# A change to a kernel

A Trainium2 kernel in Tile for eight cores. Each change is traced through the code before it is run; then its result is given, and at the end why.

## The reference

~~~python
import numpy as np
import jax
import jax.numpy as jnp
def _softmax(x, axis=-1):
    return jax.nn.softmax(x, axis=axis)
def _gelu(x):
    return jax.nn.gelu(x, approximate=True)
def _silu(x):
    return jax.nn.silu(x)
def _sigmoid(x):
    return jax.nn.sigmoid(x)
def _layernorm(x, axis=-1, eps=1e-05):
    m = jnp.mean(x, axis=axis, keepdims=True)
    v = jnp.var(x, axis=axis, keepdims=True)
    return (x - m) / jnp.sqrt(v + eps)
def _scatter_add(tgt, idx, src, axis=0):
    return tgt.at[idx].add(src)
def _segment_sum(src, seg, n):
    return jax.ops.segment_sum(src, seg, n)
kernel_name = 'mk_seq_preln_d1_jaxref_r8_d3fe8d'
def setup_float32(seed: int=0):
    np.random.seed(seed)
    _w = jnp.asarray
    def _L0_attn_setup():
        import jax, jax.numpy as jnp
        import numpy as np
        H = 8
        LN_EPS = 1e-05
        key = jax.random.key(0)
        ks = jax.random.split(key, 4)
        B, S, D = (4, 256, 128)
        x = jax.random.normal(ks[0], (B, S, D), dtype=jnp.float32)
        sc = 1.0 / np.sqrt(D)
        Wq = jax.random.normal(ks[1], (D, D), dtype=jnp.float32) * sc
        Wk = jax.random.normal(ks[2], (D, D), dtype=jnp.float32) * sc
        Wv = jax.random.normal(ks[3], (D, D * H), dtype=jnp.float32) * sc
        return {'x': x, 'Wq': Wq, 'bq': jnp.zeros((D,), jnp.float32), 'Wk': Wk, 'bk': jnp.zeros((D,), jnp.float32), 'Wv': Wv, 'bv': jnp.zeros((D * H,), jnp.float32), 'gamma': jnp.ones((D,), jnp.float32), 'beta': jnp.zeros((D,), jnp.float32)}
    _L0_attn_in = _L0_attn_setup()
    def _L0_ffn_setup():
        import jax, jax.numpy as jnp
        import numpy as np
        NUM_EXPERTS = 8
        TOP_K = 2
        D_MODEL = 128
        D_HID = 512
        BATCH, SEQ = (2, 256)
        key = jax.random.key(0)
        ks = jax.random.split(key, 5)
        s = 0.02
        return {'x': jax.random.normal(ks[0], (BATCH, SEQ, D_MODEL), dtype=jnp.float32), 'Wg': jax.random.normal(ks[1], (D_MODEL, NUM_EXPERTS), dtype=jnp.float32) * s, 'bg': jnp.zeros((NUM_EXPERTS,), dtype=jnp.float32), 'W0': jax.random.normal(ks[2], (NUM_EXPERTS, D_MODEL, D_HID), dtype=jnp.float32) * s, 'b0': jnp.zeros((NUM_EXPERTS, D_HID), dtype=jnp.float32), 'W1': jax.random.normal(ks[3], (NUM_EXPERTS, D_MODEL, D_HID), dtype=jnp.float32) * s, 'b1': jnp.zeros((NUM_EXPERTS, D_HID), dtype=jnp.float32), 'W2': jax.random.normal(ks[4], (NUM_EXPERTS, D_HID, D_MODEL), dtype=jnp.float32) * s, 'b2': jnp.zeros((NUM_EXPERTS, D_MODEL), dtype=jnp.float32)}
    _L0_ffn_in = _L0_ffn_setup()
    _d = {'L0_attn_x': _L0_attn_in['x'], 'L0_attn_Wq': _L0_attn_in['Wq'], 'L0_attn_bq': _L0_attn_in['bq'], 'L0_attn_Wk': _L0_attn_in['Wk'], 'L0_attn_bk': _L0_attn_in['bk'], 'L0_attn_Wv': _L0_attn_in['Wv'], 'L0_attn_bv': _L0_attn_in['bv'], 'L0_attn_gamma': _L0_attn_in['gamma'], 'L0_attn_beta': _L0_attn_in['beta'], 'L0_ffn_Wg': _L0_ffn_in['Wg'], 'L0_ffn_bg': _L0_ffn_in['bg'], 'L0_ffn_W0': _L0_ffn_in['W0'], 'L0_ffn_b0': _L0_ffn_in['b0'], 'L0_ffn_W1': _L0_ffn_in['W1'], 'L0_ffn_b1': _L0_ffn_in['b1'], 'L0_ffn_W2': _L0_ffn_in['W2'], 'L0_ffn_b2': _L0_ffn_in['b2']}
    _x0 = _d['L0_attn_x']
    _d['L0_attn_x'] = jax.random.normal(jax.random.fold_in(jax.random.key(0), 1), (2, 2048, 128), dtype=_x0.dtype)
    del _x0
    return _d
def reference_float32(L0_attn_x, L0_attn_Wq, L0_attn_bq, L0_attn_Wk, L0_attn_bk, L0_attn_Wv, L0_attn_bv, L0_attn_gamma, L0_attn_beta, L0_ffn_Wg, L0_ffn_bg, L0_ffn_W0, L0_ffn_b0, L0_ffn_W1, L0_ffn_b1, L0_ffn_W2, L0_ffn_b2):
    def _L0_attn_ref(x, Wq, bq, Wk, bk, Wv, bv, gamma, beta):
        import jax, jax.numpy as jnp
        import numpy as np
        H = 8
        LN_EPS = 1e-05
        B, S, D = x.shape
        dk = D // H
        mu = jnp.mean(x, axis=-1, keepdims=True)
        var = jnp.mean(jnp.square(x - mu), axis=-1, keepdims=True)
        xn = (x - mu) * jax.lax.rsqrt(var + LN_EPS) * gamma + beta
        q = (xn @ Wq + bq).reshape(B, S, H, dk).transpose(0, 2, 1, 3)
        k = (xn @ Wk + bk).reshape(B, S, H, dk).transpose(0, 2, 1, 3)
        v = (xn @ Wv + bv).reshape(B, S, H, D).transpose(0, 2, 1, 3)
        scores = jnp.einsum('bhsd,bhtd->bhst', q, k) / jnp.sqrt(jnp.asarray(dk, x.dtype))
        p = jax.nn.softmax(scores, axis=-1)
        att = jnp.einsum('bhst,bhtd->bhsd', p, v)
        out = att.reshape(S, B, D, H).sum(axis=-1).reshape(B, S, D)
        return out
    def _L0_ffn_ref(x, Wg, bg, W0, b0, W1, b1, W2, b2):
        import jax, jax.numpy as jnp
        import numpy as np
        NUM_EXPERTS = 8
        TOP_K = 2
        D_MODEL = 128
        D_HID = 512
        BATCH, SEQ = (2, 256)
        n, s, d = x.shape
        gate_logits = x @ Wg + bg
        top_vals, top_idx = jax.lax.top_k(gate_logits, TOP_K)
        w = jax.nn.softmax(top_vals, axis=-1)
        combine = jnp.sum(jax.nn.one_hot(top_idx, NUM_EXPERTS, dtype=x.dtype) * w[..., None], axis=-2)
        xf = x.reshape(n * s, d)
        h = jnp.einsum('td,edh->eth', xf, W0) + b0[:, None, :]
        g = jax.nn.silu(jnp.einsum('td,edh->eth', xf, W1) + b1[:, None, :])
        y = jnp.einsum('eth,ehd->etd', h * g, W2) + b2[:, None, :]
        out = jnp.einsum('te,etd->td', combine.reshape(n * s, NUM_EXPERTS), y)
        return out.reshape(n, s, d)
    x = L0_attn_x
    x = x + _L0_attn_ref(_layernorm(x, axis=-1), L0_attn_Wq, L0_attn_bq, L0_attn_Wk, L0_attn_bk, L0_attn_Wv, L0_attn_bv, L0_attn_gamma, L0_attn_beta)
    x = x + _L0_ffn_ref(_layernorm(x, axis=-1), L0_ffn_Wg, L0_ffn_bg, L0_ffn_W0, L0_ffn_b0, L0_ffn_W1, L0_ffn_b1, L0_ffn_W2, L0_ffn_b2)
    return x
_drawn_inputs = setup_float32
def setup_float32(seed=0):
    import zlib
    import numpy as np
    out = dict(_drawn_inputs(seed))
    spreads = {'L0_attn_bq': (0.0, 0.1),
     'L0_attn_bk': (0.0, 2.0),
     'L0_attn_bv': (0.0, 0.1),
     'L0_attn_gamma': (1.0, 0.2),
     'L0_attn_beta': (0.0, 0.1),
     'L0_ffn_bg': (0.0, 0.1),
     'L0_ffn_b0': (0.0, 0.8),
     'L0_ffn_b1': (0.0, 0.8),
     'L0_ffn_b2': (0.0, 0.493)}
    factors = {'L0_ffn_W0': 6.904, 'L0_ffn_W1': 6.964, 'L0_ffn_W2': 6.312}
    for name, (base, spread) in spreads.items():
        noise = np.random.default_rng([zlib.crc32(name.encode()), seed]).standard_normal(out[name].shape)
        drawn = base * np.exp(spread * noise) if base else spread * noise
        out[name] = jnp.asarray(drawn.astype(out[name].dtype))
    for name, factor in factors.items():
        out[name] = (out[name] * factor).astype(out[name].dtype)
    return out
def setup_inputs():
    return {k: jnp.asarray(v).astype(jnp.bfloat16) for k, v in setup_float32(0).items()}
def reference(**inputs):
    out = reference_float32(**{k: v.astype(jnp.float32) for k, v in inputs.items()})
    return jax.tree.map(lambda v: v.astype(jnp.bfloat16), out)
~~~

## The kernel

This version passes the check below. Parts that the changes do not touch are left out, as marked.

~~~python
import numpy as np
import concourse.bass as bass
import concourse.tile as tile
from concourse import mybir
from concourse.masks import make_identity
F32 = mybir.dt.float32
BF16 = mybir.dt.bfloat16
F16 = mybir.dt.float16
U32 = mybir.dt.uint32
AF = mybir.ActivationFunctionType
OP = mybir.AluOpType
AX = mybir.AxisListType
EPS = 1e-5
SHIFT = 7.0
def input_shard_spec():
    hp = ("core_b", "hbm")
    return {
        "L0_attn_x": ("core_a", None, None),
        "L0_attn_Wq": (None, hp),
        "L0_attn_bq": (hp,),
        "L0_attn_Wk": (None, hp),
        "L0_attn_bk": (hp,),
        "L0_attn_Wv": (None, hp),
        "L0_attn_bv": (hp,),
    }
def kernel(tc, ins, outs):
    nc = tc.nc
    x = ins["L0_attn_x"]
    out = outs[0]
    pe, dve, act, pool, sp = nc.tensor, nc.vector, nc.scalar, nc.gpsimd, nc.sync
    import contextlib
    with contextlib.ExitStack() as st:
        cst = st.enter_context(tc.sbuf_pool(name="cst", bufs=1))
        wrk = st.enter_context(tc.sbuf_pool(name="wrk", bufs=2))
        slw = st.enter_context(tc.sbuf_pool(name="slw", bufs=1))
        ppool = st.enter_context(tc.sbuf_pool(name="pp", bufs=8))
        psS = st.enter_context(tc.psum_pool(name="psS", bufs=2))
        psP = st.enter_context(tc.psum_pool(name="psP", bufs=1))
        xt = cst.tile([128, 16, 128], BF16, name="xt")
        xsrc = x[0].rearrange("(p n) d -> p n d", n=16)
        wk = cst.tile([128, 32], BF16, name="wk")
        wq = cst.tile([128, 32], BF16, name="wq")
        wv = cst.tile([128, 256], BF16, name="wv")
        gba = cst.tile([128, 1], BF16, name="gba")
        gbb = cst.tile([128, 1], BF16, name="gbb")
        bqr = cst.tile([1, 32], BF16, name="bqr")
        bvr = cst.tile([8, 32], BF16, name="bvr")
        xr = cst.tile([128, 2, 2, 128], BF16, name="xr")
        sp.dma_start(out=xt[:, 0:4, :], in_=xsrc[:, 0:4, :])
        sp.dma_start(out=gba[:], in_=ins["L0_attn_gamma"][:].rearrange("(p o) -> p o", o=1))
        sp.dma_start(out=wk[:], in_=ins["L0_attn_Wk"][:, :])
        sp.dma_start(out=wq[:], in_=ins["L0_attn_Wq"][:, :])
        sp.dma_start(out=xt[:, 4:8, :], in_=xsrc[:, 4:8, :])
        sp.dma_start(out=gbb[:], in_=ins["L0_attn_beta"][:].rearrange("(p o) -> p o", o=1))
        sp.dma_start(out=bqr[:], in_=ins["L0_attn_bq"][:].rearrange("(o c) -> o c", o=1))
        sp.dma_start(out=wv[:], in_=ins["L0_attn_Wv"][:, :])
        sp.dma_start(out=xt[:, 8:12, :], in_=xsrc[:, 8:12, :])
        sp.dma_start(out=xt[:, 12:16, :], in_=xsrc[:, 12:16, :])
        sp.dma_start(out=bvr[:], in_=ins["L0_attn_bv"][:].rearrange("(c k) -> k c", k=8))
        pid = sp.partition_id()
        xrows = x[0][bass.ds((pid % 4) * 512, 512), :]
        w1s = cst.tile([128, 8, 512], BF16, name="w1s")
        w0s = cst.tile([128, 8, 512], BF16, name="w0s")
        w2s = cst.tile([128, 8, 4, 128], BF16, name="w2s")
        w1b = cst.tile([128, 8, 512], BF16, name="w1b")
        w0b = cst.tile([128, 8, 512], BF16, name="w0b")
        W0, W1, W2 = ins["L0_ffn_W0"], ins["L0_ffn_W1"], ins["L0_ffn_W2"]
        wg = cst.tile([128, 8], BF16, name="wg")
        wgb = cst.tile([128, 8], BF16, name="wgb")
        b2 = cst.tile([8, 128], BF16, name="b2")
        for k in range(2):
            es = slice(4 * k, 4 * k + 4)
            for ws, wb, W in ((w1s, w1b, W1), (w0s, w0b, W0)):
                sp.dma_start(out=ws[0:127, es], in_=W[es, 0:127, :].rearrange("e d h -> d e h"))
                sp.dma_start(out=wb[0:127, es], in_=W[es, 127:128, :].rearrange("e o h -> o e h").broadcast_to([127, 4, 512]))
            if k == 0:
                sp.dma_start(out=w1s[127:128, :, :], in_=ins["L0_ffn_b1"][:, :].unsqueeze(0))
                sp.dma_start(out=w0s[127:128, :, :], in_=ins["L0_ffn_b0"][:, :].unsqueeze(0))
                sp.dma_start(out=xr[:], in_=xrows.rearrange("(h p u) d -> p h u d", h=2, u=2))
                sp.dma_start(out=wg[0:127], in_=ins["L0_ffn_Wg"][0:127, :])
                dve.memset(wgb[:], 0.0)
                sp.dma_start(out=wgb[0:127], in_=ins["L0_ffn_Wg"][127:128, :].broadcast_to([127, 8]))
                sp.dma_start(out=wg[127:128], in_=ins["L0_ffn_bg"][:].unsqueeze(0))
                sp.dma_start(out=b2[:], in_=ins["L0_ffn_b2"][:, :])
        for k in range(2):
            es = slice(4 * k, 4 * k + 4)
            sp.dma_start(out=w2s[:, es], in_=W2[es, :, :].rearrange("e (j p) d -> p e j d", p=128))
        scr = cst.tile([128, 1], F32, name="scr")
        zz = cst.tile([128, 512], BF16, name="zz")
        idb = cst.tile([128, 128], BF16, name="idb")
        idf = cst.tile([128, 128], F32, name="idf")
        amat = cst.tile([128, 128], F32, name="amat")
        gw = cst.tile([128, 128], F32, name="gw")
        wvf = cst.tile([128, 32], F32, name="wvf")
        gv = cst.tile([128, 32], F32, name="gv")
        ones1 = cst.tile([8, 128], BF16, name="ones1")
        oneb = cst.tile([1, 1], BF16, name="oneb")
        mhalf = cst.tile([128, 8], F32, name="mhalf")
        ebase = cst.tile([128, 1], F32, name="ebase")
        mone = cst.tile([128, 1], F32, name="mone")
        vall = cst.tile([128, 16, 2, 17], F16, name="vall")
        sgn = cst.tile([128, 2], F32, name="sgn")
        iota = cst.tile([128, 8], F32, name="iota")
        res01 = cst.tile([128, 2, 128], BF16, name="res01")
        res2 = cst.tile([128, 128], BF16, name="res2")
        res3 = cst.tile([128, 128], BF16, name="res3")
        res = [res01[:, 0], res01[:, 1], res2[:], res3[:]]
        okt = [cst.tile([128, 8], BF16, name=f"okt{k}") for k in range(2)]
        gd1 = cst.tile([128, 8], BF16, name="gd1")
        gd2 = cst.tile([128, 8], BF16, name="gd2")
        onec = cst.tile([128, 1], BF16, name="onec")
        idh = cst.tile([128, 128], F16, name="idh")
        kT = cst.tile([128, 2048], BF16, name="kT")
        qT = [cst.tile([128, 2048], BF16, name=f"qT{h}") for h in range(2)]
        xff = [cst.tile([128, 128], F32, name=f"xff{u}") for u in range(4)]
        ET = mybir.EngineType
# ... lines 117 to 119 left out
        dve.memset(scr[:], 1.0)
        act.activation(scr[:], scr[:], AF.Exp)
        dve.memset(zz[:], 0.0)
        def warm(n, tag):
            wm = psP.tile([128, 512], F32, name="wm", tag=tag)
            for _ in range(n):
                pe.matmul(wm[:], zz[:, 0:128], zz[:], start=True, stop=True)
        warm(2, "y")
        warm(2, "h")
        dve.memset(gw[:, 32:96], 0.0)
        dve.tensor_copy(idf[:], idb[:])
        dve.tensor_scalar(amat[:], idf[:], 1.0 / 128.0, None, OP.subtract)
        KPAD = float(np.array([0x3F803F80], dtype=np.uint32).view(np.float32)[0])
        assert -4.0 * SHIFT / 32.0 == -0.875
        QPAD = float(np.array([0xBF60BF60], dtype=np.uint32).view(np.float32)[0])
        def pad(t, c0, c1, v):
            pool.memset(t[96:128, c0 * 512 : c1 * 512].bitcast(F32), v)
        pad(kT, 0, 1, KPAD)
        pad(qT[0], 0, 1, QPAD)
        pool.memset(oneb[:], 1.0)
        pool.memset(mhalf[:], -0.5)
# ... lines 141 to 143 left out
        pool.memset(ebase[:], 2.718281828459045)
        pad(qT[0], 1, 2, QPAD)
        pad(kT, 1, 4, KPAD)
        for e in range(8):
            pool.memset(iota[:, e : e + 1], float(e))
# ... lines 149 to 156 left out
        gbf = cst.tile([128, 2], F32, name="gbf")
        wh = cst.tile([128, 3, 96], BF16, name="wh")
        wvh = cst.tile([128, 32], BF16, name="wvh")
        wvl = cst.tile([128, 32], BF16, name="wvl")
        wr3 = cst.tile([128, 2, 96], BF16, name="wr3")
        bq3 = cst.tile([1, 2, 96], BF16, name="bq3")
        wl = cst.tile([128, 3, 96], BF16, name="wl")
        qb = cst.tile([128, 2], F32, name="qb")
        bvb = cst.tile([128, 32], F32, name="bvb")
        xrb = cst.tile([128, 2, 2, 128], F32, name="xrb")
        xT = cst.tile([128, 2048], BF16, name="xT")
        Rb = cst.tile([96, 2048], F32, name="Rb")
        stt_ = cst.tile([128, 16, 6], F32, name="bnst")
        mv = cst.tile([128, 16, 2], F32, name="mv")
        vv = cst.tile([128, 16], F32, name="vv")
        rr = cst.tile([128, 16], F32, name="rr")
        wps = {}
        def prep_w1():
            dve.tensor_copy(gbf[:, 0:1], gba[:])
            dve.tensor_scalar(gw[:, 0:32], wk[:], gbf[:, 0:1], None, OP.mult)
            dve.tensor_scalar(gw[:, 32:128].rearrange("p (h c) -> p h c", c=48)[:, :, 0:16], wq[:].rearrange("p (h c) -> p h c", h=2), gbf[:, 0:1], None, OP.mult)
            wps["k"] = psP.tile([128, 128], F32, name="wps", tag="pv")
            pe.matmul(wps["k"][:, 0:96], amat[:], gw[:, 0:96], start=True, stop=True)
            rep = wps["k"][:, 0:96].rearrange("p (a c) -> p a c", a=3).unsqueeze(2).broadcast_to([128, 3, 3, 32])
            act.copy(wh[:].rearrange("p a (r c) -> p a r c", r=3), rep)
        def prep_w2():
            rep = wps["k"][:, 0:96].rearrange("p (a c) -> p a c", a=3).unsqueeze(2).broadcast_to([128, 3, 3, 32])
            dve.tensor_tensor(wl[:].rearrange("p a (r c) -> p a r c", r=3), rep, wh[:].rearrange("p a (r c) -> p a r c", r=3), OP.subtract)
        def prep_qb():
            pool.memset(wr3[:], 0.0)
            pool.memset(bq3[:], 0.0)
            for h in range(2):
                hs = slice(h * 16, h * 16 + 16)
                pool.tensor_copy(wr3[:, h].rearrange("p (r c) -> p r c", r=3)[:, :, hs], wq[:, hs].unsqueeze(1).broadcast_to([128, 3, 16]))
                pool.tensor_copy(bq3[:, h].rearrange("p (r c) -> p r c", r=3)[:, :, hs], bqr[:, hs].unsqueeze(1).broadcast_to([1, 3, 16]))
        def qb_mm():
            t = psP.tile([128, 2], F32, name="qbp", tag="pv")
            wps["q"] = t
            for h in range(2):
                pe.matmul(t[0:96, h : h + 1], wr3[:, h, :], gbb[:],
                          start=(h == 0), stop=False, skip_group_check=True)
                pe.matmul(t[0:96, h : h + 1], bq3[:, h, :], oneb[:],
                          start=False, stop=(h == 1), skip_group_check=True)
        def prep_qb2():
            dve.tensor_copy(qb[0:96, :], wps["q"][0:96, :])
        def prep_v():
            dve.tensor_copy(gbf[:, 1:2], gbb[:])
            dve.tensor_reduce(wvf[:], wv[:].rearrange("p (c k) -> p c k", k=8), AX.X, OP.add)
            dve.tensor_scalar(gv[:], wvf[:], gbf[:, 0:1], None, OP.mult)
            t = psP.tile([128, 32], F32, name="wvp", tag="pv")
            wps["v"] = t
            pe.matmul(t[:], amat[:], gv[:], start=True, stop=True)
        def prep_v2():
            t = wps["v"]
            dve.tensor_copy(wvh[:], t[:])
            dve.tensor_tensor(wvl[:], t[:], wvh[:], OP.subtract)
        def prep_bv2():
            t = psP.tile([128, 32], F32, name="bvp", tag="g")
            wps["b"] = t
            pe.matmul(t[:], gbf[:, 1:2].broadcast_to([128, 128]), wvf[:], start=True, stop=False)
            pe.matmul(t[:], ones1[:], bvr[:], start=False, stop=True)
        def prep_bv4():
            dve.tensor_copy(bvb[:], wps["b"][:])
        def prep_bv3():
            for h in range(2):
                pool.tensor_tensor(
                    xrb[:, h].rearrange("p u (a b) -> p (u a) b", b=16), xr[:, h].rearrange("p u (a b) -> p (u a) b", b=16),
                    bvb[:, h * 16 : h * 16 + 16].unsqueeze(1).broadcast_to([128, 16, 16]), OP.add)
        def stats(c, now=True):
            ns = range(4 * c, 4 * c + 4)
            cs = slice(4 * c, 4 * c + 4)
            for n in ns:
                dve.bn_stats(stt_[:, n, :], xt[:, n, :])
            for n in ns:
                dve.bn_aggr(mv[:, n, :], stt_[:, n, :])
            dve.tensor_scalar(vv[:, cs], mv[:, cs, 1], 1.0 + EPS, EPS * EPS, OP.mult, OP.add)
            if now:
                rpow(c)
        def stats_a(c):
            for n in range(4 * c, 4 * c + 4):
                dve.bn_stats(stt_[:, n, :], xt[:, n, :])
        def stats_b(c):
            cs = slice(4 * c, 4 * c + 4)
            for n in range(4 * c, 4 * c + 4):
                dve.bn_aggr(mv[:, n, :], stt_[:, n, :])
            dve.tensor_scalar(vv[:, cs], mv[:, cs, 1], 1.0 + EPS, EPS * EPS, OP.mult, OP.add)
        def rpow(c):
            cs = slice(4 * c, 4 * c + 4)
            pool.tensor_tensor(rr[:, cs], vv[:, cs], mhalf[:, 0:4], OP.pow)
        PT = {}
        def trans(c, eng, tag):
            th = psP.tile([128, 512], BF16, name="th", tag=tag)
            for k in range(4):
                pe.transpose(th[:, k * 128 : k * 128 + 128], xt[:, 4 * c + k, :], idb[:])
            eng(xT[:, c * 512 : c * 512 + 512], th[:])
        def rbc_mm(c, tag="h"):
            rp = psP.tile([128, 512], F32, name="rp", tag=tag)
            PT[("r", c)] = rp
            for k in range(4):
                n = 4 * c + k
                pe.transpose(rp[0:96, k * 128 : k * 128 + 128], rr[:, n : n + 1].broadcast_to([128, 96]), idf[:])
        def rbc_ev(c, eng):
            eng(Rb[:, c * 512 : c * 512 + 512], PT.pop(("r", c))[0:96, :])
        def rbc(c, eng):
            rbc_mm(c)
            rbc_ev(c, eng)
        def proj_mm(j, c, ps):
            sl = slice(c * 512, c * 512 + 512)
            pe.matmul(ps[0:96, :], wh[:, j, :], xT[:, sl], start=True, stop=False)
            pe.matmul(ps[0:96, :], wl[:, j, :], xT[:, sl], start=False, stop=True)
        def proj_tmp(c, ps):
            tmp = wrk.tile([96, 512], F32, name="ptmp", tag="ptmp", bufs=3)
            dve.tensor_tensor(tmp[:], ps[0:96, :], Rb[:, c * 512 : c * 512 + 512], OP.mult)
            return tmp
        def proj_hi(j, c, tmp, eng):
            sl = slice(c * 512, c * 512 + 512)
            if j == 0:
                (act.copy if eng is act else eng.tensor_copy)(kT[0:96, sl], tmp[:])
            elif eng is act:
                act.activation(qT[j - 1][0:96, sl], tmp[:], AF.Identity, bias=qb[0:96, j - 1 : j])
            else:
                eng.tensor_scalar(qT[j - 1][0:96, sl], tmp[:], qb[0:96, j - 1 : j], None, OP.add)
        def proj_lo(j, c, tmp, eng):
            sl = slice(c * 512, c * 512 + 512)
            if j == 0:
                eng.tensor_tensor(kT[64:96, sl], tmp[64:96, :], kT[64:96, sl], OP.subtract)
            else:
                dst = qT[j - 1][32:64, sl]
                eng.scalar_tensor_tensor(dst, tmp[32:64, :], qb[32:64, j - 1 : j], dst, OP.add, OP.subtract)
        def proj_a(j, c, tag):
            ps = psP.tile([128, 512], F32, name="pj", tag=tag)
            proj_mm(j, c, ps)
            PT[(j, c)] = proj_tmp(c, ps)
        def proj_a1(j, c, tag):
            ps = psP.tile([128, 512], F32, name="pj", tag=tag)
            PT[(j, c)] = ps
            pe.matmul(ps[0:96, :], wh[:, j, :], xT[:, c * 512 : c * 512 + 512], start=True, stop=False)
        def proj_a2(j, c):
            ps = PT[(j, c)]
            pe.matmul(ps[0:96, :], wl[:, j, :], xT[:, c * 512 : c * 512 + 512], start=False, stop=True)
            PT[(j, c)] = proj_tmp(c, ps)
        def proj_b(j, c, hi, lo):
            tmp = PT.pop((j, c))
            proj_hi(j, c, tmp, hi)
            proj_lo(j, c, tmp, lo)
        def proj_b1(j, c):
            proj_hi(j, c, PT[(j, c)], dve)
        def proj_b2(j, c):
            proj_lo(j, c, PT[(j, c)], dve)
        def proj_all(j, c, tag, hi, lo):
            ps = psP.tile([128, 512], F32, name="pj", tag=tag)
            proj_mm(j, c, ps)
            tmp = proj_tmp(c, ps)
            proj_hi(j, c, tmp, hi)
            proj_lo(j, c, tmp, lo)
        def vproj(c, tag):
            vp = psP.tile([128, 8, 32], F32, name="vp", tag=tag)
            PT[("v", c)] = vp
            for k in range(8):
                n = 8 * c + k
                tsl = slice(n * 128, n * 128 + 128)
                pe.matmul(vp[:, k, :], xT[:, tsl], wvh[:], start=(k == 0), stop=False, skip_group_check=True)
                pe.matmul(vp[:, k, :], xT[:, tsl], wvl[:], start=False, stop=(k == 7), skip_group_check=True)
        def vproj_b(c):
            cs = slice(8 * c, 8 * c + 8)
            vp = PT.pop(("v", c))
            dve.tensor_tensor(vall[:, cs, :, 0:16], vp[:].rearrange("p k (h c) -> p k h c", h=2),
                              rr[:, cs].unsqueeze(2).unsqueeze(3).broadcast_to([128, 8, 2, 16]), OP.mult)
        wgf = cst.tile([128, 8], F32, name="wgf")
        b2h = cst.tile([8, 128], BF16, name="b2h")
        b2f = cst.tile([8, 128], BF16, name="b2f")
        def prep_expert(e):
            for ws, wb in ((w1s, w1b), (w0s, w0b)):
                pool.tensor_tensor(ws[0:127, e, :], ws[0:127, e, :], wb[0:127, e, :], OP.subtract)
        def prep_gate():
            pool.tensor_tensor(wgf[:], wg[:], wgb[:], OP.subtract)
            pool.tensor_scalar(b2f[:], b2[:], 2.0, None, OP.mult)
            pool.tensor_scalar(b2h[:], b2[:], 0.5, None, OP.mult)
        P_ = {}
        S_ = {}
        PV = {}
        ST = {}
        def qk(un, st, keep=0):
            hl, u = un // 2, un % 2
            s = psS.tile([128, 1024], F32, name="S", tag="S")
            if keep:
                pe.matmul(s[:, 0:keep], kT[:, 0:128], qT[0][:, 0:keep], start=True, stop=True)
            for k, (i, c) in enumerate(st):
                o = u * 1024 + c * 512
                pe.matmul(s[:, k * 512 : k * 512 + 512], kT[:, i * 128 : i * 128 + 128], qT[hl][:, o : o + 512], start=True, stop=True)
            S_[(un, tuple(st))] = s
        def ex(un, st):
            s = S_.pop((un, tuple(st)))
            p = ppool.tile([128, 1024], F16, name="p", tag="p")
            act.activation(p[:], s[:], AF.Exp, scale=0.25)
            P_[(un, tuple(st))] = p
        def pvs(un, st, stop=False):
            hl = un // 2
            first = un not in PV
            if first:
                PV[un] = psP.tile([128, 8, 17], F32, name="pvt", tag="pv")
            pv = PV[un]
            p = P_.pop((un, tuple(st)))
            for k, (i, c) in enumerate(st):
                for m in range(4):
                    pe.matmul(pv[:, c * 4 + m, :], p[:, k * 512 + m * 128 : k * 512 + m * 128 + 128], vall[:, i, hl, :],
                              start=(first and k == 0 and m == 0), stop=stop, skip_group_check=True)
        def pre_a(un):
            hl, u = un // 2, un % 2
            pv = PV.pop(un)
            rec = wrk.tile([128, 8], F32, name="rec")
            dve.reciprocal(rec[:], pv[:, :, 16])
            x1 = wrk.tile([128, 128], F32, name="x1")
            x1v = x1[:].rearrange("p (a b) -> p a b", a=8)
            dve.tensor_tensor(x1v, pv[:, :, 0:16], rec[:].unsqueeze(2).broadcast_to([128, 8, 16]), OP.mult)
            ST[un] = dict(x1=x1, rec=rec, silu=un == 3)
        def check(un):
            rec = ST[un]["rec"]
            pool.tensor_scalar(gd1[:], rec[:], 1.6e-5, None, OP.is_gt)
            pool.tensor_scalar(gd2[:], rec[:], 16.0, None, OP.is_lt)
            pool.tensor_tensor(gd1[:], gd1[:], gd2[:], OP.mult)
            pool.tensor_tensor(okt[0][:], okt[0][:], gd1[:], OP.mult)
        FL = {}
        def verdict(k, tag):
            v = psP.tile([1, 1], F32, name="vd", tag=tag)
            for j in range(8):
                pe.matmul(v[:], onec[:], okt[k][:, j : j + 1], start=(j == 0), stop=(j == 7))
            FL["v"] = v
        def verdict2(k):
            fi = cst.tile([1, 1], mybir.dt.int32, name=f"vi{k}")
            dve.tensor_scalar(fi[:], FL["v"][:], 1023.5, None, OP.is_lt)
            FL[k] = fi
        def flag(k):
            return nc.values_load_multi_w_load_instructions(FL[k][0:1, 0:1], min_val=0, max_val=1, bass_reorder=False)[1][0]
        def slow_att(un):
            hl, u = un // 2, un % 2
            pv = psP.tile([128, 8, 17], F32, name="pvt", tag="pv")
            PV[un] = pv
            for m in range(8):
                qs = qT[hl][:, u * 1024 + m * 128 : u * 1024 + m * 128 + 128]
                mx = wrk.tile([128, 4], F32, name="mx")
                def score(c):
                    sc = psP.tile([128, 512], F32, name="sc", tag="gh"[c % 2])
                    pe.matmul(sc[:], qs, kT[:, c * 512 : c * 512 + 512], start=True, stop=True)
                    return sc
                for c in range(4):
                    dve.tensor_reduce(mx[:, c : c + 1], score(c)[:], AX.X, OP.max)
                nm = wrk.tile([128, 1], F32, name="nm")
                dve.tensor_reduce(nm[:], mx[:], AX.X, OP.max)
                dve.tensor_scalar(nm[:], nm[:], -0.25, None, OP.mult)
                for c in range(4):
                    p = wrk.tile([128, 512], F16, name="p2")
                    act.activation(p[:], score(c)[:], AF.Exp, scale=0.25, bias=nm[:])
                    pt = psP.tile([128, 512], F16, name="pt", tag="y")
                    for j in range(4):
                        pe.transpose(pt[:, j * 128 : j * 128 + 128], p[:, j * 128 : j * 128 + 128], idh[:])
                    ps = wrk.tile([128, 512], F16, name="ps")
                    dve.tensor_copy(ps[:], pt[:])
                    for j in range(4):
                        i = c * 4 + j
                        pe.matmul(pv[:, m, :], ps[:, j * 128 : j * 128 + 128], vall[:, i, hl, :],
                                  start=(m == 0 and i == 0), stop=(m == 7 and i == 15), skip_group_check=True)
        slow_ = False
        def slow(un):
            nonlocal wrk, slow_
# ... lines 422 to 434 left out
            rs_ = slw.tile([128, 128], BF16, name="rs_")
# ... lines 436 to 445 left out
        def pre_a2(un):
            hl, u = un // 2, un % 2
            x1 = ST[un]["x1"]
            (pool if un in (1, 2) else dve).tensor_tensor(x1[:], x1[:], xrb[:, hl, u, :], OP.add)
        def pre_a3(un):
            x1 = ST[un]["x1"]
            bs = wrk.tile([128, 6], F32, name="bs")
            m2 = wrk.tile([128, 2], F32, name="m2")
            dve.bn_stats(bs[:], x1[:])
            dve.bn_aggr(m2[:], bs[:])
            ve = wrk.tile([128, 1], F32, name="ve")
            (pool if un in (1, 2) else dve).tensor_scalar(ve[:], m2[:, 1:2], EPS, None, OP.add)
            rs = wrk.tile([128, 1], F32, name="rs")
            pool.tensor_tensor(rs[:], ve[:], mhalf[:, 0:1], OP.pow)
            ST[un].update(m2=m2, rs=rs)
        def pre_b(un):
            d = ST[un]
            xn = xff[un]
            (pool if un in (1, 2) else dve).tensor_scalar(xn[:, 0:127], d["x1"][:, 0:127], d["m2"][:, 0:1], d["rs"][:], OP.subtract, OP.mult)
        def pre_c(un, tag="y", between=None):
            d = ST[un]
            xn = xff[un]
            tp = psP.tile([128, 128], F32, name="tp", tag=tag)
            pe.transpose(tp[:], xn[:], idf[:])
            xTb = wrk.tile([128, 128], BF16, name="xTb")
            xTf = wrk.tile([128, 128], F32, name="xTf")
            dve.tensor_copy(xTb[:], tp[:])
            if between:
                between()
            dve.tensor_copy(xTf[:], tp[:])
            d["xTb"], d["xTf"] = xTb, xTf
        def gate_a(un, tag="y"):
            gate_a1(un, tag)
            gate_a2(un)
            gate_a3(un)
            gate_a4(un)
        def gate_a1(un, tag):
            d = ST[un]
            lg = psP.tile([128, 8], F32, name="lg", tag=tag)
            pe.matmul(lg[:], d["xTf"][:], wgf[:], start=True, stop=True)
            d["lg"] = lg
        def gate_a2(un):
            d = ST[un]
            lg = d["lg"]
            lgs = wrk.tile([128, 8], F32, name="lgs")
            dve.tensor_copy(lgs[:], lg[:])
            d["lgs"] = lgs
        def gate_a3(un):
            d = ST[un]
            d["m8"] = wrk.tile([128, 8], F32, name="m8")
            dve.max(d["m8"][:], d["lgs"][:])
        def gate_a4(un):
            d = ST[un]
            d["i8"] = wrk.tile([128, 8], U32, name="i8")
            dve.max_index(d["i8"][:], d["m8"][:], d["lgs"][:])
        def gate_b(un):
            d = ST[un]
            m8, i8 = d["m8"], d["i8"]
            df = wrk.tile([128, 1], F32, name="df")
            pool.tensor_tensor(df[:], m8[:, 1:2], m8[:, 0:1], OP.subtract)
            e_ = wrk.tile([128, 1], F32, name="ex")
            pool.tensor_tensor(e_[:], ebase[:], df[:], OP.pow)
            idx = wrk.tile([128, 2], F32, name="idx")
            pool.tensor_copy(idx[:], i8[:, 0:2])
            sm = wrk.tile([128, 1], F32, name="sm")
            pool.tensor_scalar(sm[:], e_[:], 1.0, 1.0 if d["silu"] else 2.0, OP.add, OP.mult)
            w1 = wrk.tile([128, 1], F32, name="w1")
            pool.tensor_tensor(w1[:], sm[:], mone[:], OP.pow)
            w2 = wrk.tile([128, 1], F32, name="w2")
            pool.tensor_tensor(w2[:], w1[:], e_[:], OP.mult)
            c1 = wrk.tile([128, 8], F32, name="c1")
            cc = wrk.tile([128, 8], F32, name="cc")
            pool.tensor_scalar(c1[:], iota[:], idx[:, 0:1], w1[:], OP.is_equal, OP.mult)
            pool.tensor_scalar(cc[:], iota[:], idx[:, 1:2], w2[:], OP.is_equal, OP.mult)
            pool.tensor_tensor(cc[:], cc[:], c1[:], OP.add)
            ccb = wrk.tile([128, 8], BF16, name="ccb")
            pool.tensor_copy(ccb[:], cc[:])
            d["cc"], d["ccb"] = cc, ccb
        def gate_b0(un):
            d = ST[un]
            df = wrk.tile([128, 1], F32, name="df")
            dve.tensor_tensor(df[:], d["m8"][:, 1:2], d["m8"][:, 0:1], OP.subtract)
            d["df"] = df
        def gate_b1(un):
            d = ST[un]
            th = wrk.tile([128, 1], F32, name="thd")
            act.activation(th[:], d["df"][:], AF.Tanh, scale=0.5)
            d["th"] = th
        def gate_b2(un):
            d = ST[un]
            oh = wrk.tile([128, 2, 8], F32, name="oh")
            dve.tensor_tensor(oh[:], iota[:].unsqueeze(1).broadcast_to([128, 2, 8]), d["i8"][:, 0:2].unsqueeze(2).broadcast_to([128, 2, 8]), OP.is_equal)
            oa = wrk.tile([128, 8], F32, name="oa")
            ob = wrk.tile([128, 8], F32, name="ob")
            dve.tensor_tensor(ob[:], oh[:, 1], oh[:, 0], OP.subtract)
            dve.tensor_tensor(oa[:], oh[:, 0], oh[:, 1], OP.add)
            cc = wrk.tile([128, 8], F32, name="cc")
            ccb = wrk.tile([128, 8], BF16, name="ccb")
            dve.scalar_tensor_tensor(ccb[:], ob[:], d["th"][:], oa[:], OP.mult, OP.add)
            dve.scalar_tensor_tensor(cc[:], ob[:], d["th"][:], oa[:], OP.mult, OP.add)
            d["cc"], d["ccb"] = cc, ccb
        def gate_c(un, tag="y"):
            d = ST[un]
            ct = psP.tile([8, 128], BF16, name="ct", tag=tag)
            pe.transpose(ct[:], d["ccb"][:], idb[:])
            cts = wrk.tile([8, 128], BF16, name="cts")
            d["cts"], d["ct"] = cts, ct
            if un != 3 or slow_:
                gate_c2(un)
        def gate_c2(un):
            d = ST[un]
            dve.tensor_copy(d["cts"][:], d["ct"][:])
        def gate_d(un, tag="y"):
            d = ST[un]
            bp = psP.tile([128, 128], F32, name="bp", tag=tag)
            pe.matmul(bp[:], d["cts"][:], (b2 if d["silu"] else b2f)[:], start=True, stop=True)
            d["bp"] = bp
            if un != 3 or slow_:
                gate_d2(un)
        def gate_d2(un):
            d = ST[un]
            dve.tensor_tensor(d["x1"][:], d["x1"][:], d["bp"][:], OP.add)
        def ffn_upg(un, e, big=False):
            d = ST[un]
            if big:
                gh = psS.tile([128, 1024], F32, name="S", tag="S")
                g, h = gh[:, 0:512], gh[:, 512:1024]
            else:
                g = psP.tile([128, 512], F32, name="g", tag="g")[:]
                h = psP.tile([128, 512], F32, name="h", tag="h")[:]
            d[("gh", e)] = (g, h)
            for j in range(4):
                pe.matmul(g[:, j * 128 : j * 128 + 128], w1s[:, e, j * 128 : j * 128 + 128], d["xTb"][:], start=(j == 0), stop=(j == 3), skip_group_check=True)
        def ffn_uph(un, e, xs=None):
            d = ST[un]
            xs = d["xTb"][:] if xs is None else xs
            h = d[("gh", e)][1]
            for j in range(4):
                pe.matmul(h[:, j * 128 : j * 128 + 128], w0s[:, e, j * 128 : j * 128 + 128], xs, start=(j == 0), stop=(j == 3), skip_group_check=True)
        def ffn_nl(un, e, between=None):
            d = ST[un]
            g, h = d.pop(("gh", e))
            if d["silu"] or un == 2 and e >= 5:
                f = 2.0 if not d["silu"] else 1.0 if slow_ else 0.5
                sl = wrk.tile([128, 512], BF16, name="sl", bufs=8)
                act.activation(sl[:], g, AF.Silu)
                if between:
                    between()
                if e in (1, 2, 4, 5, 6, 7) and (un, e) != (2, 5) or f == 2.0 and e != 5:
                    hc = wrk.tile([128, 512], BF16, name="hc", bufs=6)
                    act.activation(hc[:], h, AF.Copy, scale=f)
                    h = hc[:]
                d[("s", e)] = (sl, h)
            else:
                t = wrk.tile([128, 512], F32, name="t")
                act.activation(t[:], g, AF.Tanh, scale=0.5)
                s = wrk.tile([128, 512], F32, name="s")
                dve.scalar_tensor_tensor(s[:], t[:], 1.0, g, OP.add, OP.mult)
                d[("s", e)] = (s, h)
        def ffn_nl_a(un, e):
            d = ST[un]
            g, h = d.pop(("gh", e))
            sl = wrk.tile([128, 512], BF16, name="sl", bufs=8)
            act.activation(sl[:], g, AF.Silu)
            d[("s", e)] = (sl, h)
            d[("gh", e)] = (g, h)
        def ffn_nl_b(un, e):
            d = ST[un]
            d.pop(("gh", e))
            sl, h = d[("s", e)]
            hc = wrk.tile([128, 512], BF16, name="hc", bufs=6)
            act.activation(hc[:], h, AF.Copy, scale=0.5)
            d[("s", e)] = (sl, hc[:])
        def ffn_nl2(un, e):
            d = ST[un]
            s, h = d.pop(("s", e))
            uu = wrk.tile([128, 512], BF16, name="uu", bufs=4)
            if not slow_ and (un, e) in ((2, 5), (3, 0), (3, 3)):
                dve.scalar_tensor_tensor(uu[:], s[:], 2.0 if un == 2 else 0.5, h, OP.mult, OP.mult)
            else:
                dve.tensor_tensor(uu[:], s[:], h, OP.mult)
            d[("u", e)] = uu
        def ffn_down(un, e, tag="y"):
            d = ST[un]
            uu = d.pop(("u", e))
            y = psP.tile([128, 128], F32, name="yt", tag=tag) if tag else psS.tile([128, 1024], F32, name="S", tag="S")[:, 0:128]
            for j in range(4):
                pe.matmul(y[:, :], uu[:, j * 128 : j * 128 + 128], w2s[:, e, j, :], start=(j == 0), stop=(j == 3))
            d[("y", e)] = y
        def ffn_acc(un, e):
            d = ST[un]
            y = d.pop(("y", e))
            acc = d["x1"]
            if e == 7:
                if "res" not in d:
                    d["res"] = res[un]
                acc = d["res"]
            dve.scalar_tensor_tensor(acc if e == 7 and acc is res[un] else acc[:], y[:, :], d["cc"][:, e : e + 1], d["x1"][:], OP.mult, OP.add)
        outr = out[:, :, :].rearrange("b s d -> (b s) d").rearrange("(r h p u) d -> h p r (u d)", r=8, h=2, u=2)
        def send(id, src, n, dst):
            evt = cst.tile([128, 8, n], BF16, name=f"ev{id}")
            with tc.collective(replica_groups=[list(range(8))], shared_outs=[evt[:]], sems=1) as cc:
                (recv,) = cc.sems
                cc.remote_dma_broadcast_einops(evt[:], src, remote_sem=recv, repeat="R p f -> S p R f")
                cc.wait_inc(recv, 16, acquire=[evt[:]])
            sp.dma_start(out=dst, in_=evt[:])
        acp, dcp = act.copy, dve.tensor_copy
        A = [[(0, 0), (1, 0)], [(2, 0), (3, 0)], [(0, 1), (1, 1)], [(2, 1), (3, 1)]]
        F = [[(i, 0), (i, 1)] for i in range(16)]
        trans(0, acp, "g")
        stats(0)
        warm(3, "h")
        prep_w1()
        trans(1, acp, "y")
        prep_qb()
        rbc(0, acp)
        stats(1)
        prep_w2()
        k0 = psS.tile([128, 1024], F32, name="S", tag="S")
        q0 = psS.tile([128, 1024], F32, name="S", tag="S")
        proj_mm(0, 0, k0[:, 0:512])
        proj_mm(1, 0, q0[:, 0:512])
        qb_mm()
        rbc_mm(1)
        warm(4, "y")
        tk = proj_tmp(0, k0[:, 0:512])
        tq = proj_tmp(0, q0[:, 0:512])
        proj_hi(0, 0, tk, act)
        prep_qb2()
        stats_a(2)
        proj_hi(1, 0, tq, act)
        pad(qT[0], 2, 4, QPAD)
        proj_lo(0, 0, tk, pool)
        rbc_ev(1, acp)
        proj_lo(1, 0, tq, dve)
        stats_b(2)
        rpow(2)
        trans(2, acp, "g")
        trans(3, acp, "pv")
        p1 = psP.tile([128, 512], F32, name="pj", tag="y")
        proj_mm(1, 1, p1)
        qk(0, A[0])
        ex(0, A[0])
        p2 = psP.tile([128, 512], F32, name="pj", tag="h")
        proj_mm(0, 1, p2)
        qk(0, A[1])
        tq = proj_tmp(1, p1)
        pad(qT[1], 0, 4, QPAD)
        proj_hi(1, 1, tq, dve)
        tk = proj_tmp(1, p2)
        proj_lo(1, 1, tq, dve)
        rbc_mm(2, "g")
        p1 = psP.tile([128, 512], F32, name="pj", tag="y")
        proj_mm(0, 2, p1)
        rbc_ev(2, acp)
        ex(0, A[1])
        proj_hi(0, 1, tk, dve)
        proj_lo(0, 1, tk, pool)
        qk(0, A[2])
        ex(0, A[2])
        p2 = psP.tile([128, 512], F32, name="pj", tag="h")
        proj_mm(0, 3, p2)
        qk(0, A[3])
        ex(0, A[3])
        stats_a(3)
        stats_b(3)
        rpow(3)
        qk(0, F[4])
        prep_v()
        prep_bv2()
        tk = proj_tmp(2, p1)
        prep_v2()
        prep_bv4()
        proj_hi(0, 2, tk, dve)
        proj_lo(0, 2, tk, pool)
        PT[(0, 3)] = None
        seq = [(un, F[i]) for un in range(4) for i in range(16)]
        seq[0:4] = [(0, st) for st in A]
        ev = {}
        def k3_tmp():
            PT[(0, 3)] = proj_tmp(3, p2)
        def at(g, f, *a):
            ev.setdefault(g, []).append((f, a))
        at(4, rbc_mm, 3, "y")
        at(5, rbc_ev, 3, acp)
        at(5, vproj, 0, "pv")
        at(5, vproj_b, 0)
# ... lines 733 to 737 left out
        for j, c, g1, g2, g3, tag in ((1, 2, 6, 7, 8, "y"), (2, 0, 9, 10, 11, "g"), (1, 3, 11, 12, 13, "y"),
# ... lines 739 to 741 left out
            if c < 2 or j < 2:
                at(g3, proj_b, j, c, dve, dve)
            else:
                at(g3, proj_b1, j, c)
                at(g3 + 2, proj_b2, j, c)
# ... lines 747 to 749 left out
        for un in range(3):
# ... lines 751 to 760 left out
            for e in range(8):
                s5 = un == 2 and e == 5
                at(o + 4 + 2 * e + s5, ffn_upg, un, e)
                at(o + 4 + 2 * e + s5, ffn_uph, un, e)
                late = 4 if un == 2 and e == 5 else 0
                at(o + 4 + 2 * e + late, ffn_nl, un, e)
                at(o + 4 + 2 * e + max(late, e == 7), ffn_nl2, un, e)
# ... lines 768 to 773 left out
        for g in range(4, 64):
            evs = ev.get(g, [])
            def run(*fs):
                for f, a in evs:
                    if f in fs:
                        f(*a)
            if g == 63:
                evs = [(f, a) for f, a in evs if f is not ffn_acc or a[1] == 4]
            ex(*seq[g])
            last = g % 16 == 0
            if g % 16 == 4 and g > 16:
# ... lines 785 to 787 left out
                pvs(*seq[g - 1])
            else:
                run(ffn_upg)
                if g < 16 or g % 16 == 1:
# ... lines 792 to 795 left out
                if 16 <= g < 63 and g % 16 != 1:
                    qk(*seq[g + 1])
            for f in (order_b if g % 16 == 4 and g > 16 else order):
                run(f)
            for f, a in evs:
# ... lines 801 to 803 left out
        def rem(f, e):
            for f_, a in rest:
                if f_ is f and a[1] == e:
                    f(*a) if f is not ffn_upg else f(*a, True)
        def wsm(n):
            wm = psP.tile([128, 512], F32, name="wms", tag="pv")
            for _ in range(n):
                pe.matmul(wm[:], zz[:, 0:128], zz[:], start=True, stop=True)
# ... lines 812 to 831 left out
        def pre_c2():
            FL["f"] = flag(0)
            ffn_down(2, 6, None)
            ffn_acc(2, 6)
        pre_c(3, "pv", pre_c2)
        fA = FL["f"]
        with tc.If(fA == 0, preferred_fallthrough_block=True) as cond:
# ... lines 839 to 860 left out
            def up(e):
                ffn_upg(3, e, True)
                ffn_uph(3, e)
                ffn_nl(3, e)
# ... lines 865 to 873 left out
            cb = psP.tile([128, 2, 128], F32, name="cb", tag="g")
            for k in range(2):
                pe.matmul(cb[:, k, :], idb[0:8, 6 + k : 7 + k].broadcast_to([8, 128]), d3["cts"][:], start=(k == 0), stop=(k == 1), skip_group_check=True)
            xc = wrk.tile([128, 2, 128], BF16, name="xc")
# ... lines 878 to 885 left out
            y67 = psP.tile([128, 128], F32, name="y67", tag="g")
# ... lines 887 to 912 left out
~~~

## The check

Each version is built for the chip and then run in the instruction-level simulator with its race detector on. The run must end, and the outputs must be finite and agree with the reference within bounds. A version can fail by a data race, a semaphore race, a deadlock, NaN or inf, wrong values, a read of memory that it has not written, or a refusal by the build. The simulator fills memory that was never written with NaN and refuses most reads of bytes that still belong to an earlier tile. Tile gives a tile its slot at its first write; tiles of one tag take their slots in the order in which the code first writes them, while other ready work may be reordered; a deadlock over slots is found when the kernel is built. The race detector takes semaphore waits and drains, with what follows from them, as order. Queue order serves between TensorE's matmuls and transposes, except in the row-tile case below; on another engine it does not order a compute instruction's write after an earlier compute instruction's read, whatever the distance. It also counts as data races, when nothing orders them, two engines on one PSUM bank and 32-partition quadrant, reads included; two matmuls from different row tiles of one tiling mode into one bank and quadrant; and two Pool instructions in which different Q7 cores both read or both write the same 16 partitions, the cores being counted from each operand's start partition. A wait on an engine's compute instruction covers its earlier compute instructions. Most reads of SBUF or PSUM bytes last written under another tensor's name are refused, padding included.

## Change 1, to the kernel above

~~~diff
--- before.py
+++ after.py
@@ -262,8 +262,7 @@
             rbc_ev(c, eng)
         def proj_mm(j, c, ps):
             sl = slice(c * 512, c * 512 + 512)
-            pe.matmul(ps[0:96, :], wh[:, j, :], xT[:, sl], start=True, stop=False)
-            pe.matmul(ps[0:96, :], wl[:, j, :], xT[:, sl], start=False, stop=True)
+            pe.matmul(ps[0:96, :], wh[:, j, :], xT[:, sl], start=True, stop=True)
         def proj_tmp(c, ps):
             tmp = wrk.tile([96, 512], F32, name="ptmp", tag="ptmp", bufs=3)
             dve.tensor_tensor(tmp[:], ps[0:96, :], Rb[:, c * 512 : c * 512 + 512], OP.mult)
@@ -290,10 +289,9 @@
         def proj_a1(j, c, tag):
             ps = psP.tile([128, 512], F32, name="pj", tag=tag)
             PT[(j, c)] = ps
-            pe.matmul(ps[0:96, :], wh[:, j, :], xT[:, c * 512 : c * 512 + 512], start=True, stop=False)
+            pe.matmul(ps[0:96, :], wh[:, j, :], xT[:, c * 512 : c * 512 + 512], start=True, stop=True)
         def proj_a2(j, c):
             ps = PT[(j, c)]
-            pe.matmul(ps[0:96, :], wl[:, j, :], xT[:, c * 512 : c * 512 + 512], start=False, stop=True)
             PT[(j, c)] = proj_tmp(c, ps)
         def proj_b(j, c, hi, lo):
             tmp = PT.pop((j, c))
~~~

### Trace

1. The diff, in order.
   - `proj_mm`: the `wl[:, j, :]` matmul goes; the `wh` matmul on `ps[0:96, :]` becomes `start=True, stop=True`. It touches tiles "pj", `k0[:, 0:512]` and `q0[:, 0:512]`.
   - `proj_a1`: the same flag change on a "pj" tile.
   - `proj_a2`: its `wl` matmul goes; only `proj_tmp` remains.
   No tile, tag, shape or DMA is added.

2. Is any PSUM read unwritten? `proj_tmp` reads `ps[0:96, :]`, 512 fp32 columns, one bank. The `wh` matmul writes all 96 partitions (`wh[:, j, :]` has 96 columns) and all 512 columns with `start=True`. The first trip is `proj_mm(0, 0, k0[:, 0:512])`, a middle one `proj_mm(0, 2, p1)`, the last of this form `proj_mm(0, 3, p2)`; each covers the read region. `start=True` overwrites, so no old sum enters. The single matmul is a complete group, as the Trainium skill describes under "PSUM — Partial Sum Buffer" (first and last flag together).

3. Is any order lost? In `proj_a1`/`proj_a2`, `PT[(j, c)] = ps` is written by PE and later read by `dve.tensor_tensor(tmp[:], ps[0:96, :], ...)`. The DVE wait formerly rested on the `wl` matmul and now falls on the `wh` matmul, which is the last writer of the same tile; Tile derives it from that access. No bank has a new second user: the tile keeps its slot until the same DVE read.

4. Could the slots deadlock? The "pj" tiles are still first written by the `wh` matmul at the same point and released after the same `proj_tmp`. `prep_w2` still reads `wps["k"]`, tag "pv", before `qb_mm` takes "pv", so that release is unchanged. `wl` is now written but not read, which only removes a dependency of PE on DVE. Nothing new waits.

5. What value is lost? `act.copy(wh..., rep)` rounds the centred, gamma-scaled weight to bf16, and `prep_w2` forms `wl` = exact minus `wh`. The sum `wh + wl` carried about 16 significant bits; now 8 remain. A bf16 step is 2^-7 of the binade, so the rms error is about 2^-7 / 3.46 / 1.4, or 0.0016 of each weight. Summed over 128 independent inputs, each q and k is off by about 0.0016 of its size.

6. Does a later step restore it? `proj_hi` and `proj_lo` split the fp32 `tmp` into bf16 high and low rows, 32 each, so the QK matmul keeps q and k to about 16 bits. They split the already wrong `tmp`; the weight error is present in both parts. Nothing restores it. The error is also a fixed matrix, so it does not average out over keys.

7. How far does it move attention? q and k are of order 1, dk is 16, the scale 0.25, so scores have a spread near 1. The score error is about sqrt(2) * 0.0016 = 0.0023 of that. The attention output, after the sum over 8 consecutive columns, is about 0.25, so its change is near 0.0006. On the bf16 output alone this is below a rounding step and harmless.

8. Does the gate amplify it? `dve.max` and `dve.max_index` choose two of eight experts from fp32 logits. Wg has spread 0.02, so logits spread about 0.23, and 0.25 with bg. The difference of two logits moves by 0.02 * sqrt(2) * sqrt(128) * 0.0006, about 0.0002. The second and third of eight logits lie about 0.1 apart on average, so the gap density near zero is about 10 per unit. The flip rate is roughly 10 * 0.5 * 0.00015 = 0.0008 per token; over 4096 tokens, about three flips.

9. Did the earlier version have such flips? Its remaining roundings are f16 `p` and `vall`, averaged over 2048 keys: about 2e-5 in the output, thus near 0.1 flips. The removed term was therefore the one holding the selection to the reference.

10. What does a flip cost? The two softmax weights are close to 0.5, since the logits differ by about 0.1. A flipped token replaces roughly half its expert mix by another expert; W0, W1 and W2 are scaled by over 6 and `b2` has spread 0.493, so the row is off by order 1 across 128 columns. `check` tests only `rec` ranges, so the slow path does not catch it.

11. Weighing: no race, deadlock, NaN or illegal operand appears. A few whole rows are forecast to carry the wrong expert, finite but wrong. The doubt is the exact bound and the small chance of zero flips. The forecast is wrong values.

Verdict before the run: it gives wrong values (chance of passing: 32 in 100).

### Result

The version gave wrong values.

~~~text
AssertionError: relative error 2.928880e-02 > 2e-2
assert 0.02928879606153375 < 0.02
~~~

## Trying a fix

Step 5 found it: without `wl`, q and k keep only the 8-bit weights of `wh`, and steps 8 and 10 carry that into expert choices. The likely flips give the message's relative error 0.0293 against 0.02. The remaining matmul needs weights with more bits, which F16 supplies.

~~~diff
--- before.py
+++ after.py
@@ -156,7 +156,7 @@
         pool.tensor_copy(idh[:], idb[:])
         gbf = cst.tile([128, 2], F32, name="gbf")
-        wh = cst.tile([128, 3, 96], BF16, name="wh")
-        wvh = cst.tile([128, 32], BF16, name="wvh")
-        wvl = cst.tile([128, 32], BF16, name="wvl")
+        wh = cst.tile([128, 3, 96], F16, name="wh")
+        wvh = cst.tile([128, 32], F16, name="wvh")
+        wvl = cst.tile([128, 32], F16, name="wvl")
         wr3 = cst.tile([128, 2, 96], BF16, name="wr3")
         bq3 = cst.tile([1, 2, 96], BF16, name="bq3")
@@ -165,5 +165,5 @@
         bvb = cst.tile([128, 32], F32, name="bvb")
         xrb = cst.tile([128, 2, 2, 128], F32, name="xrb")
-        xT = cst.tile([128, 2048], BF16, name="xT")
+        xT = cst.tile([128, 2048], F16, name="xT")
         Rb = cst.tile([96, 2048], F32, name="Rb")
         stt_ = cst.tile([128, 16, 6], F32, name="bnst")
~~~

F16 holds 11 significant bits, so the weight error falls eightfold, to about 0.0002, and the trace's three flips fall to about 0.4. The bf16 inputs fit F16 except for tiny values, and `wvh`, `wvl` follow so that every matmul on `xT` has one dtype. Tile sizes, slots and order stay. The risks are one remaining flip and a use of these tiles in a left-out line; passing is likelier than not. Chance of passing: 80 in 100.

The patched version passed the check.

The run confirms that F16 `wh`, `xT`, `wvh` and `wvl` together bring the error within 2e-2 with one matmul per q and k projection; it does not show the flip count, and the patched version was not run on a chip. It cures the fault and keeps the deletions, but holds about 11 weight bits where the pair held about 16. `prep_w2` still fills `wl`, which no printed line reads. F16 `wvh` and `wvl` were not tested alone.

## Why change 1 failed

The deciding rule comes from the code: `wh` plus `wl` held the weight, and `wh` in bf16 alone does not. Before the change the second matmul, accumulating on the first, protected q and k. No run shows the flipped rows. A chip would compute with the same rounded weights, so it would be harmed too; that was not run.

The trace in hindsight. Steps 5 and 8 decided it: the 0.0016 weight error, then the top-2 gate that turns a 0.0002 logit shift into whole-row changes. Those numbers recount correctly.

Step 6 is false in "high and low rows, 32 each". `kT[0:96]` is filled with high parts and only `kT[64:96]` is replaced, and `qT` gets low parts only in rows 32:64, so each has 64 high rows and 32 low.

Step 9 is false in "remaining roundings are f16 `p` and `vall`". `wl`, `wvl` and the low rows round to bf16 as well, though far more finely.

Steps 7 to 10 rest on estimated spreads, and "off by order 1" is a guess. The first result settles the doubt over the bound. The patched version's pass fits weight precision as the cause, but neither run shows the number of flips.

To carry over. When a change drops the low half of a hi/lo bf16 split, carry the rounding error through to any discrete choice downstream, here a top-2 gate, and count expected flips over all tokens; the smooth error alone can look harmless.
